# Moving the high-part rounding of the FFN expert weights from GpSimd to ScalarE, with GpSimd keeping only the low-part subtraction

A Trainium2 kernel in raw Bass, reviewed for correctness before it was run.

## The reference

~~~python
import numpy as np
import jax
import jax.numpy as jnp
def _softmax(x, axis=-1):
    return jax.nn.softmax(x, axis=axis)
def _gelu(x):
    return jax.nn.gelu(x, approximate=True)
def _silu(x):
    return jax.nn.silu(x)
def _sigmoid(x):
    return jax.nn.sigmoid(x)
def _layernorm(x, axis=-1, eps=1e-05):
    m = jnp.mean(x, axis=axis, keepdims=True)
    v = jnp.var(x, axis=axis, keepdims=True)
    return (x - m) / jnp.sqrt(v + eps)
def _scatter_add(tgt, idx, src, axis=0):
    return tgt.at[idx].add(src)
def _segment_sum(src, seg, n):
    return jax.ops.segment_sum(src, seg, n)
kernel_name = 'mk_xattn_ffn_d1_seqx_r8_134eed'
def setup_inputs(seed: int=0):
    np.random.seed(seed)
    _w = jnp.asarray
    def _rec_inputs():
        import jax
        import jax.numpy as jnp
        _rk = jax.random.key(seed)
        x = -0.0003929 + 0.9999 * jax.random.normal(jax.random.fold_in(_rk, 1), (2, 256, 256), jnp.float32)
        _lenS = 256 - jax.random.randint(jax.random.fold_in(_rk, 7), (2,), 0, max(1, 256 // 4) + 1, jnp.int32)
        _lenS2 = 512 - jax.random.randint(jax.random.fold_in(_rk, 8), (2,), 0, max(1, 512 // 4) + 1, jnp.int32)
        _ctx_2048P = jax.random.normal(jax.random.fold_in(_rk, 11), (2, 16, 256), jnp.float32)
        _ctx_2048c = jax.random.dirichlet(jax.random.fold_in(_rk, 511), 0.3 * jnp.ones((16,), jnp.float32), (2, 512))
        _ctx_2048t = jnp.einsum('bsk,bkd->bsd', _ctx_2048c, _ctx_2048P)
        _ctx_2048t = _ctx_2048t * jax.lax.rsqrt(jnp.mean(jnp.square(_ctx_2048t)) + 1e-12) * 0.953939
        ctx_2048 = -0.000514642 + 1.00011 * (_ctx_2048t + 0.3 * jax.random.normal(jax.random.fold_in(_rk, 611), (2, 512, 256), jnp.float32))
        _validS = jnp.arange(256)[None, :] < _lenS[:, None]
        _validS2 = jnp.arange(512)[None, :] < _lenS2[:, None]
        _causal = jnp.tril(jnp.ones((256, 256), dtype=bool))
        mask_BxSxS2_ff0 = jnp.where(jnp.ones((2, 256, 512), dtype=bool), 0.0, -1000000000.0).astype(jnp.float32)
        return (x, ctx_2048, mask_BxSxS2_ff0)
    x, ctx_2048, mask_BxSxS2_ff0 = _rec_inputs()
    def _L0_xattn_setup():
        import jax, jax.numpy as jnp
        import numpy as np
        NUM_HEADS = 16
        EPS = 1e-08
        def _dyn_quant(x):
            s = jnp.maximum(jnp.max(jnp.abs(x), axis=-1, keepdims=True) / 127.0, EPS)
            q = jnp.clip(jnp.round(x / s), -127.0, 127.0)
            return (q, s)
        def _quant_weight(w):
            s = jnp.maximum(jnp.max(jnp.abs(w), axis=1, keepdims=True) / 127.0, EPS)
            q = jnp.clip(jnp.round(w / s), -127.0, 127.0)
            return (q, s)
        def _w8a8_linear(x, w, b):
            qx, sx = _dyn_quant(x)
            qw, sw = _quant_weight(w)
            y = jnp.einsum('bnc,oc->bno', qx, qw) * (sx * sw[:, 0])
            return y + b
        key = jax.random.key(seed)
        ks = jax.random.split(key, 9)
        B, N, L, C = (2, 512, 64, 256)
        sc = 0.02
        return {'x': jax.random.normal(ks[0], (B, N, C), jnp.float32), 'cond': jax.random.normal(ks[1], (B, L, C), jnp.float32), 'mask': jnp.zeros((B, N, L), jnp.float32), 'wq': jax.random.normal(ks[2], (C, C), jnp.float32) * sc, 'bq': jnp.zeros((C,), jnp.float32), 'wk': jax.random.normal(ks[3], (C, C), jnp.float32) * sc, 'bk': jnp.zeros((C,), jnp.float32), 'wv': jax.random.normal(ks[4], (C, C), jnp.float32) * sc, 'bv': jnp.zeros((C,), jnp.float32), 'wo': jax.random.normal(ks[5], (C, C), jnp.float32) * sc, 'bo': jnp.zeros((C,), jnp.float32)}
    _L0_xattn_all = _L0_xattn_setup()
    _L0_xattn_in = {k: v for k, v in _L0_xattn_all.items() if k in ('wq', 'bq', 'wk', 'bk', 'wv', 'bv', 'wo', 'bo')}
    del _L0_xattn_all
    def _L0_ffn_setup():
        import jax, jax.numpy as jnp
        import numpy as np
        NUM_EXPERTS = 32
        TOP_K = 8
        THRESHOLD = 0.8
        HIDDEN = 256
        INTER = 96
        key = jax.random.key(seed)
        k1, k2, k3, k4 = jax.random.split(key, 4)
        hidden_states = jax.random.normal(k1, (2, 128, HIDDEN), jnp.float32)
        gate_weight = jax.random.normal(k2, (NUM_EXPERTS, HIDDEN), jnp.float32) * 0.02
        gate_up_proj = jax.random.normal(k3, (NUM_EXPERTS, 2 * INTER, HIDDEN), jnp.float32) * 0.02
        down_proj = jax.random.normal(k4, (NUM_EXPERTS, HIDDEN, INTER), jnp.float32) * 0.02
        return {'hidden_states': hidden_states, 'gate_weight': gate_weight, 'gate_up_proj': gate_up_proj, 'down_proj': down_proj}
    _L0_ffn_all = _L0_ffn_setup()
    _L0_ffn_in = {k: v for k, v in _L0_ffn_all.items() if k in ('gate_weight', 'gate_up_proj', 'down_proj')}
    del _L0_ffn_all
    return {'x': x, 'ctx_2048': ctx_2048, 'mask_BxSxS2_ff0': mask_BxSxS2_ff0, 'L0_xattn_wq': _L0_xattn_in['wq'], 'L0_xattn_bq': _L0_xattn_in['bq'], 'L0_xattn_wk': _L0_xattn_in['wk'], 'L0_xattn_bk': _L0_xattn_in['bk'], 'L0_xattn_wv': _L0_xattn_in['wv'], 'L0_xattn_bv': _L0_xattn_in['bv'], 'L0_xattn_wo': _L0_xattn_in['wo'], 'L0_xattn_bo': _L0_xattn_in['bo'], 'L0_ffn_gate_weight': _L0_ffn_in['gate_weight'], 'L0_ffn_gate_up_proj': _L0_ffn_in['gate_up_proj'], 'L0_ffn_down_proj': _L0_ffn_in['down_proj']}
def reference(x, ctx_2048, mask_BxSxS2_ff0, L0_xattn_wq, L0_xattn_bq, L0_xattn_wk, L0_xattn_bk, L0_xattn_wv, L0_xattn_bv, L0_xattn_wo, L0_xattn_bo, L0_ffn_gate_weight, L0_ffn_gate_up_proj, L0_ffn_down_proj):
    import jax
    import jax.numpy as jnp
    def _L0_xattn_ref(x, cond, mask, wq, bq, wk, bk, wv, bv, wo, bo):
        import jax, jax.numpy as jnp
        import numpy as np
        NUM_HEADS = 16
        EPS = 1e-08
        def _dyn_quant(x):
            s = jnp.maximum(jnp.max(jnp.abs(x), axis=-1, keepdims=True) / 127.0, EPS)
            q = jnp.clip(jnp.round(x / s), -127.0, 127.0)
            return (q, s)
        def _quant_weight(w):
            s = jnp.maximum(jnp.max(jnp.abs(w), axis=1, keepdims=True) / 127.0, EPS)
            q = jnp.clip(jnp.round(w / s), -127.0, 127.0)
            return (q, s)
        def _w8a8_linear(x, w, b):
            qx, sx = _dyn_quant(x)
            qw, sw = _quant_weight(w)
            y = jnp.einsum('bnc,oc->bno', qx, qw) * (sx * sw[:, 0])
            return y + b
        B, N, C = x.shape
        L = cond.shape[1]
        H = NUM_HEADS
        D = C // H
        inv_sqrt_d = np.float32(1.0 / np.sqrt(D))
        q = _w8a8_linear(x, wq, bq).reshape(B, N, H, D).transpose(0, 2, 1, 3)
        k = (cond @ wk.T + bk).reshape(B, L, H, D).transpose(0, 2, 1, 3)
        v = (cond @ wv.T + bv).reshape(B, L, H, D).transpose(0, 2, 1, 3)
        scores = jnp.einsum('bhnd,bhld->bhnl', q, k) * inv_sqrt_d + mask[:, None]
        attn = jax.nn.softmax(scores, axis=-1)
        o = jnp.einsum('bhnl,bhld->bhnd', attn, v)
        o = o.transpose(0, 2, 1, 3).reshape(B, N, C)
        return _w8a8_linear(o, wo, bo)
    def _L0_ffn_ref(hidden_states, gate_weight, gate_up_proj, down_proj):
        import jax, jax.numpy as jnp
        import numpy as np
        NUM_EXPERTS = 32
        TOP_K = 8
        THRESHOLD = 0.8
        HIDDEN = 256
        INTER = 96
        B, S, H = hidden_states.shape
        x = hidden_states.reshape(-1, H)
        logits = x @ gate_weight.T
        probs = jax.nn.softmax(logits.astype(jnp.float32), axis=-1).astype(logits.dtype)
        top_vals, top_idx = jax.lax.top_k(probs, TOP_K)
        renorm = top_vals / jnp.clip(jnp.sum(top_vals, axis=-1, keepdims=True), 1e-12)
        cum = jnp.cumsum(renorm, axis=-1)
        num_keep = jnp.minimum(jnp.sum((cum < THRESHOLD).astype(jnp.int32), axis=-1) + 1, TOP_K)
        active = jnp.arange(TOP_K)[None, :] < num_keep[:, None]
        rw = top_vals * active.astype(top_vals.dtype)
        rw = rw / jnp.clip(jnp.sum(rw, axis=-1, keepdims=True), 1e-12)
        combine = jnp.sum(jax.nn.one_hot(top_idx, NUM_EXPERTS, dtype=rw.dtype) * rw[..., None], axis=1)
        def body(acc, params):
            w_gu, w_d, ce = params
            gu = x @ w_gu.T
            g, u = jnp.split(gu, 2, axis=-1)
            h = jax.nn.silu(g) * u
            return (acc + h @ w_d.T * ce[:, None], None)
        out, _ = jax.lax.scan(body, jnp.zeros_like(x), (gate_up_proj, down_proj, combine.T))
        return out.reshape(B, S, H)
    x = x + _L0_xattn_ref(_layernorm(x, axis=-1), ctx_2048, mask_BxSxS2_ff0, L0_xattn_wq, L0_xattn_bq, L0_xattn_wk, L0_xattn_bk, L0_xattn_wv, L0_xattn_bv, L0_xattn_wo, L0_xattn_bo)
    x = x + _L0_ffn_ref(_layernorm(x, axis=-1), L0_ffn_gate_weight, L0_ffn_gate_up_proj, L0_ffn_down_proj)
    return x
_drawn_inputs = setup_inputs
def setup_inputs(seed=0):
    import zlib
    import numpy as np
    out = dict(_drawn_inputs(seed))
    spreads = {'L0_xattn_bq': (0.0, 0.8),
     'L0_xattn_bk': (0.0, 0.8),
     'L0_xattn_bv': (0.0, 0.1),
     'L0_xattn_bo': (0.0, 0.1)}
    factors = {'L0_xattn_wq': 8.0,
     'L0_xattn_wk': 8.0,
     'L0_ffn_gate_weight': 8.0,
     'L0_ffn_gate_up_proj': 8.0,
     'L0_ffn_down_proj': 8.0}
    for name, (base, spread) in spreads.items():
        noise = np.random.default_rng([zlib.crc32(name.encode()), seed]).standard_normal(out[name].shape)
        drawn = base * np.exp(spread * noise) if base else spread * noise
        out[name] = jnp.asarray(drawn.astype(out[name].dtype))
    for name, factor in factors.items():
        out[name] = (out[name] * factor).astype(out[name].dtype)
    return out
~~~

## The kernel before

This version passed the check below.

Parts that the change does not touch are left out, as marked.

~~~python
from contextlib import ExitStack
import concourse.bass as bass
from concourse import mybir
F32 = mybir.dt.float32
F32R = mybir.dt.float32r
BF16 = mybir.dt.bfloat16
ALU = mybir.AluOpType
ACT = mybir.ActivationFunctionType
AX = mybir.AxisListType
P = 128
B, N, L, C = 2, 256, 512, 256
H = 16
D = C // H
TOK = B * N
NT = TOK // P
NTB = N // P
CK = C // P
LC = L // P
HG = 4
G = H // HG
GC = HG * D
E, INTER, TOPK = 32, 96, 8
FT = E * INTER // P
WGU = CK * 2 * P
WRAW = WGU + C
PV = D + 1
KEEP = 0.8
LN_EPS = 1e-5
Q_EPS = 1e-8
QMAX = 127.0
ROUND = 12582912.0
BIG = 3.0e38
def build(nc, x, ctx_t, mask, wq, bq_t, wk_t, bk_t, wv_t, bv, wo, bo, gate_t, gu_t, down_t, out):
    with ExitStack() as stack:
        def sem(name):
            return stack.enter_context(nc.semaphore(name))
        def sb_in(scope, name, shape, dt=F32):
            return scope.enter_context(nc.sbuf_tensor(name, shape, dt))
# ... lines 39 to 47 left out
        part_mod = sb("part_mod", [P, 1])
        expert_sel = sb("expert_sel", [P, FT * P], BF16)
        x_sb = sb("x_sb", [P, NT, C])
        x_bo = sb("x_bo", [P, NT, C])
# ... lines 52 to 79 left out
        def sb(name, shape, dt=F32):
            return sb_in(first, name, shape, dt)
        expert_of = sb("expert_of", [P, FT * P], BF16)
        ctx_sb = sb("ctx_sb", [P, CK, B * L])
        ctx_hi = sb("ctx_hi", [P, CK, B * L], F32R)
        ctx_lo = sb("ctx_lo", [P, CK, B * L], F32R)
        wq_sb = sb("wq_sb", [P, CK, C])
        wk_sb = sb("wk_sb", [P, CK, C])
# ... lines 88 to 101 left out
        first.close()
        w_raw_gu = sb_in(stack, "w_raw_gu", [P, FT, WGU])
        w_raw_dn = sb_in(stack, "w_raw_dn", [P, FT, C])
        second = ExitStack()
        def sb(name, shape, dt=F32):
            return sb_in(second, name, shape, dt)
        mask_sb = sb("mask_sb", [P, NT, L])
        key = sb("key", [P, G * B * L], F32R)
        val = sb("val", [P, B, LC, H, PV])
        q_hi = sb("q_hi", [P, G * TOK], F32R)
        q_lo = sb("q_lo", [P, G * TOK], F32R)
        qm_hi = sb("qm_hi", [P, TOK], F32R)
        qm_lo = sb("qm_lo", [P, TOK], F32R)
        neg_s = sb("neg_s", [P, NT, L])
        prob = sb("prob", [P, NT, L])
        prob_t = sb("prob_t", [P, NT, L])
        second.close()
        def sb(name, shape, dt=F32):
            return sb_in(stack, name, shape, dt)
        o_sb = sb("o_sb", [P, NT, C])
        oq = sb("oq", [P, NT, C], BF16)
        oq_t = sb("oq_t", [P, NT, CK, P], BF16)
        proj = sb("proj", [P, NT, C])
        xn_t = sb("xn_t", [P, CK, TOK])
        xn_hi = sb("xn_hi", [P, CK, TOK], F32R)
        xn_lo = sb("xn_lo", [P, CK, TOK], F32R)
        r_e = sb("r_e", [P, NT, E])
        r_top = sb("r_top", [P, NT, TOPK])
        r_ren = sb("r_ren", [P, NT, TOPK])
        r_cum = sb("r_cum", [P, NT, TOPK])
        r_rw = sb("r_rw", [P, NT, TOPK])
        r_find = sb("r_find", [P, NT, TOPK])
        r_rep = sb("r_rep", [P, NT, E + TOPK])
        comb = sb("comb", [P, NT, E])
        comb3 = sb("comb3", [P, NT, 3, E])
        comb_t = sb("comb_t", [P, TOK])
        comb_part = sb("comb_part", [P, TOK], BF16)
        w_hi_gu = sb("w_hi_gu", [P, 2, WGU], F32R)
        w_lo_gu = sb("w_lo_gu", [P, 2, WGU], F32R)
        w_hi_dn = sb("w_hi_dn", [P, 2, C], F32R)
        w_lo_dn = sb("w_lo_dn", [P, 2, C], F32R)
        silu = sb("silu", [P, 2, TOK])
        gated = sb("gated", [P, 2, TOK])
        hid = sb("hid", [P, 2, TOK])
        hid_hi = sb("hid_hi", [P, 2, TOK], F32R)
        hid_lo = sb("hid_lo", [P, 2, TOK], F32R)
        y_sb = sb("y_sb", [P, NT, C])
        ps = stack.enter_context(nc.psum_tensor("ps", [P, 8, 512], F32))
        def bank(i, n=512, rows=P):
            return ps[0:rows, i, 0:n]
        def bank_bf(i, n):
            return ps[:, i, 0:n // 2].bitcast(BF16)
        loads = ["x", "ctx0", "ctx1", "mask", "wq", "wo", "wk", "wv", "bq", "bk", "bv", "bo", "gate"]
        ld = {n: sem("ld_" + n) for n in loads}
        NGU = 4
        ld_gu = [sem(f"ld_gu{i}") for i in range(NGU)]
        ld_dn = sem("ld_dn")
        names = """ce_mm comb comb_part comb_sb comb_tp const_ident const_mask const_pad const_sel
            ctx_hi ctx_lo dn_mm dn_split dve_step expd g_mm gated gu_split hid hid_hi hid_lo
            k_act k_done k_mm lg_exp lg_mm lg_sub o_mm o_read oq oq_t oq_tp outer_mm pool_hi
            pool_step pt_act pt_dve pt_mm pv q_acc_read q_done q_mm qm qs_sb row_tp rows score
            sel silu sm sm_turn pool_turn std stored u_mm v_done v_mm var w_tp wk_hi wk_lo wo_sc wo_sc_mm woq
            woq_t wqq wqq_t wv_hi wv_lo x_bo xn1 xn2 xn_hi xn_lo xn_tp xq xq_t xq_tp y_done y_mm""".split()
        s = {n: sem("s_" + n) for n in names}
        block = stack.enter_context(nc.Block())
        def twice(ap):
            ap = ap.rearrange("p (g c) -> p g c", c=GC)
            return ap.unsqueeze(2).to_broadcast([ap.shape[0], ap.shape[1], 2, GC])
        def group_at(h, width, start, n):
            return bass.ds((h & (H - HG)) * (width // HG) + start, n)
        def fr(ap):
            return ap.bitcast(F32)
        def wait(eng, name, count):
            if not isinstance(count, int) or count > 0:
                eng.wait_ge(s[name], count)
        x_dram = x.rearrange("(t p) c -> p t c", p=P)
        ctx_dram = ctx_t.rearrange("(k p) n -> p k n", p=P)
        out_dram = out.rearrange("b (t p) c -> p (b t) c", p=P)
        @block.sync
        def _(sp):
            sp.dma_start(x_sb[:], x_dram).then_inc(ld["x"], 16)
            sp.dma_start(ctx_sb[:, :, 0:L], ctx_dram[:, :, 0:L]).then_inc(ld["ctx0"], 16)
            sp.dma_start(wv_sb[:], wv_t.rearrange("(k p) n -> p k n", p=P)).then_inc(ld["wv"], 16)
            sp.dma_start(bv_sb[:], bv.partition_broadcast(P)).then_inc(ld["bv"], 16)
            sp.dma_start(mask_sb[:], mask.rearrange("b (t p) l -> p (b t) l", p=P)).then_inc(ld["mask"], 16)
            sp.wait_ge(s["v_done"], B * LC)
            sp.wait_ge(s["k_done"], G * B)
            sp.wait_ge(s["q_done"], G)
            for i in range(NGU):
                cut = slice(i * FT // NGU, (i + 1) * FT // NGU)
                sp.dma_start(w_raw_gu[:, cut, :], gu_t[:, cut, :]).then_inc(ld_gu[i], 16)
                if i == 0:
                    sp.dma_start(w_raw_dn[:], down_t).then_inc(ld_dn, 16)
            for t in range(NT):
                sp.wait_ge(s["y_done"], t + 1)
                sp.dma_start(out_dram[:, t, :], y_sb[:, t, :]).then_inc(s["stored"], 16)
            sp.wait_ge(s["stored"], 16 * NT)
        @block.gpsimd
        def _(pool):
            g = nc.gpsimd
            n = [0]
            def step(ins):
                n[0] += 1
                ins.then_inc(s["pool_step"], 1)
                pool.wait_ge(s["pool_step"], n[0])
            step(g.memset(ident[:], 0.0))
            g.affine_select(out=ident[:], in_=ident[:], compare_op=ALU.not_equal, fill=1.0, base=0,
                            pattern=[[-1, P]], channel_multiplier=1).then_inc(s["const_ident"], 1)
            pool.wait_ge(s["const_ident"], 1)
            g.tensor_copy(ident_bf[:], ident[:]).then_inc(s["const_ident"], 1)
            g.memset(ones_row[:], 1.0).then_inc(s["const_ident"], 1)
# ... lines 213 to 219 left out
            step(g.tensor_tensor(part_mod[:], part_mod[:], part_step[:, 1:2], ALU.add))
            g.tensor_scalar(part_step[:, 0:1], part_col[:], 32.0, -1.0, ALU.is_ge, ALU.mult)
            g.tensor_scalar(part_step[:, 1:2], part_col[:], 64.0, -1.0, ALU.is_ge, ALU.mult).then_inc(s["const_sel"], 1)
            g.memset(val[:], 1.0).then_inc(s["const_pad"], 1)
            def low(lo, full, hi, done):
                g.tensor_tensor(lo, full, fr(hi), ALU.subtract).then_inc(s[done], 1)
            for b in range(B):
                for k in range(CK):
                    pool.wait_ge(s["ctx_hi"], b + 1)
                    at = slice(b * L, (b + 1) * L)
                    low(ctx_lo[:, k, at], ctx_sb[:, k, at], ctx_hi[:, k, at], "ctx_lo")
            step(g.memset(head_band[:], 1.0))
            band = head_band[:].rearrange("p d (a h) -> p d a h", h=HG)
            step(g.affine_select(out=band, in_=band, compare_op=ALU.is_ge, fill=0.0, base=0,
                                 pattern=[[-GC, 2], [0, G], [-D, HG]], channel_multiplier=1))
            step(g.affine_select(out=band, in_=band, compare_op=ALU.is_ge, fill=0.0, base=D - 1,
                                 pattern=[[GC, 2], [0, G], [D, HG]], channel_multiplier=-1))
            g.tensor_tensor(head_mask[:], head_band[:, 0, :], head_band[:, 1, :], ALU.add).then_inc(s["const_mask"], 1)
            g.memset(r_zero[:], 0.0)
            g.memset(r_act[:], 1.0)
            g.memset(r_p[:], -1.0).then_inc(s["const_pad"], 1)
            pool.wait_ge(s["const_pad"], 2)
            for i in range(G * B):
                if i == 1:
                    pool.wait_ge(s["k_done"], 1)
                    pool.wait_ge(s["wv_hi"], 1)
                    low(wv_lo[:], wv_sb[:], wv_hi[:], "wv_lo")
                    pool.wait_ge(s["wv_lo"], 1)
                pool.wait_ge(s["k_act"], i + 1)
                lo_rows = key[GC:P, i * L:(i + 1) * L]
                g.tensor_tensor(lo_rows, key_f[GC:P, i % 2, :], fr(lo_rows), ALU.subtract).then_inc(s["k_done"], 1)
            pool.wait_ge(s["k_done"], G * B)
            pool.wait_ge(s["const_mask"], 1)
            pool.wait_ge(s["q_done"], G)
            def mask_query(h, m):
                wait(pool, "score", h * NT + (2 * m + 2 - NT))
                pool.sem_inc(s["pool_turn"], 1)
                pool.sem_inc(s["pool_turn"], 1)
                cols = slice(m * 2 * P, (m + 1) * 2 * P)
                hm = head_mask[:, bass.ds(h, 1)].to_broadcast([P, 2 * P])
                for qm, q in ((qm_hi, q_hi), (qm_lo, q_lo)):
                    ins = g.tensor_tensor(qm[:, cols], fr(q[:, group_at(h, TOK, m * 2 * P, 2 * P)]), hm, ALU.mult)
                ins.then_inc(s["qm"], 1)
            for m in range(NT // 2):
                mask_query(0, m)
            pool.wait_ge(ld["x"], 16)
            pool.wait_ge(ld["bo"], 16)
            g.tensor_tensor(x_bo[:], x_sb[:], bo_sb[:].unsqueeze(1).to_broadcast([P, NT, C]), ALU.add).then_inc(s["x_bo"], 1)
            with pool.Fori(1, H) as h:
                for m in range(NT // 2):
                    mask_query(h, m)
            def split_gu(j, sl):
                wait(pool, "u_mm", j - 1)
                pool.sem_inc(s["pool_turn"], 1)
                raw = w_raw_gu[:, bass.ds(j, 1), :].squeeze(1)
                g.tensor_copy(w_hi_gu[:, sl, :], raw).then_inc(s["pool_hi"], 1)
                pool.wait_ge(s["pool_hi"], 2 * j + 1)
                pool.sem_inc(s["pool_turn"], 1)
                g.tensor_tensor(w_lo_gu[:, sl, :], raw, fr(w_hi_gu[:, sl, :]), ALU.subtract).then_inc(s["gu_split"], 1)
            def split_dn(j, sl):
                wait(pool, "dn_mm", j - 1)
                pool.sem_inc(s["pool_turn"], 1)
                raw = w_raw_dn[:, bass.ds(j, 1), :].squeeze(1)
                g.tensor_copy(w_hi_dn[:, sl, :], raw).then_inc(s["pool_hi"], 1)
                pool.wait_ge(s["pool_hi"], 2 * j + 2)
                pool.sem_inc(s["pool_turn"], 1)
                g.tensor_tensor(w_lo_dn[:, sl, :], raw, fr(w_hi_dn[:, sl, :]), ALU.subtract).then_inc(s["dn_split"], 1)
            pool.wait_ge(s["pv"], H * NT)
            for q in (*ld_gu, ld_dn):
                pool.wait_ge(q, 16)
            for j in range(2):
                split_gu(j, j)
                split_dn(j, j)
            for t in range(NT):
                pool.wait_ge(s["xn_hi"], t + 1)
                at = slice(t * P, (t + 1) * P)
                low(xn_lo[:, :, at], xn_t[:, :, at], xn_hi[:, :, at], "xn_lo")
            with pool.Fori(1, FT // 2) as i:
                for sl in range(2):
                    split_gu(i * 2 + sl, sl)
                    split_dn(i * 2 + sl, sl)
        @block.scalar
        def _(act):
            a = nc.scalar
            dram = lambda w: w.rearrange("(k p) n -> p k n", p=P)
            act.dma_start(wk_sb[:], dram(wk_t)).then_inc(ld["wk"], 16)
            act.dma_start(wq_sb[:], dram(wq)).then_inc(ld["wq"], 16)
            act.dma_start(ctx_sb[:, :, L:2 * L], ctx_dram[:, :, L:2 * L]).then_inc(ld["ctx1"], 16)
            for half in range(2):
                act.dma_start(bk_sb[half * GC:(half + 1) * GC, :], bk_t).then_inc(ld["bk"], 16)
                act.dma_start(bq_sb[half * GC:(half + 1) * GC, :], bq_t).then_inc(ld["bq"], 16)
            act.dma_start(wo_sb[:], dram(wo)).then_inc(ld["wo"], 16)
            act.dma_start(bo_sb[:], bo.partition_broadcast(P)).then_inc(ld["bo"], 16)
            act.dma_start(gate_sb[:], dram(gate_t)).then_inc(ld["gate"], 16)
            act.wait_ge(ld["wk"], 16)
            a.copy(wk_hi[:], twice(wk_sb[:].rearrange("p k c -> p (k c)"))).then_inc(s["wk_hi"], 1)
            act.wait_ge(ld["ctx0"], 16)
            a.copy(ctx_hi[:, :, 0:L], ctx_sb[:, :, 0:L]).then_inc(s["ctx_hi"], 1)
            act.wait_ge(ld["ctx1"], 16)
            a.copy(ctx_hi[:, :, L:2 * L], ctx_sb[:, :, L:2 * L]).then_inc(s["ctx_hi"], 1)
            act.wait_ge(s["var"], 1)
            a.activation(ln_std[:, 0, :], ln_var[:, 0, :], ACT.Sqrt).then_inc(s["std"], 1)
            act.wait_ge(ld["wv"], 16)
            a.copy(wv_hi[:], wv_sb[:]).then_inc(s["wv_hi"], 1)
            act.wait_ge(ld["bk"], 32)
            def key_out(i):
                act.wait_ge(s["k_mm"], i + 1)
                gi = i // B
                a.activation(key[:, i * L:(i + 1) * L], bank(i % 2), ACT.Identity, bias=bk_sb[:, gi:gi + 1])
                if i >= 2:
                    act.wait_ge(s["k_done"], i - 1)
                a.activation(key_f[GC:P, i % 2, :], ps[GC:P, i % 2, :], ACT.Identity,
                             bias=bk_sb[GC:P, gi:gi + 1]).then_inc(s["k_act"], 1)
            for i in range(5):
                key_out(i)
            act.wait_ge(s["xq_tp"], 1)
            a.copy(xq_t[:].rearrange("p k n -> p (k n)"), bank_bf(4, CK * TOK)).then_inc(s["xq_t"], 1)
            act.wait_ge(s["w_tp"], 1)
            a.copy(wqq_t[:], twice(bank_bf(5, CK * C))).then_inc(s["wqq_t"], 1)
            act.wait_ge(s["row_tp"], 1)
            a.copy(x_scale_row[:], bank(6, TOK, 1))
            a.copy(wq_scale_row[:], twice(bank(7, C, 1)))
            a.copy(wo_scale_row[:], ps[0:1, 7, C:2 * C]).then_inc(s["rows"], 1)
            for i in range(5, G * B):
                key_out(i)
            act.wait_ge(s["w_tp"], 2)
            a.copy(woq_t[:].rearrange("p k n -> p (k n)"), bank_bf(4, CK * C)).then_inc(s["woq_t"], 1)
            for i in range(G):
                act.wait_ge(s["outer_mm"], i + 1)
                if i >= 2:
                    act.wait_ge(s["q_acc_read"], i - 1)
                a.copy(q_scale[:, i % 2, :], bank(6 + i % 2)).then_inc(s["qs_sb"], 1)
            act.wait_ge(s["wo_sc_mm"], 1)
            a.copy(wo_scale[:], bank(5, C)).then_inc(s["wo_sc"], 1)
            def exponent(h, t):
                n = h * NT + t
                act.wait_ge(s["sm"], n + 1)
                wait(act, "pt_mm", n - 3)
                a.activation(prob[:, t, :], neg_s[:, t, :], ACT.Exp, bias=neg_max[:, t:t + 1],
                             scale=-1.0).then_inc(s["expd"], 1)
            def move_transposed(h, t):
                n = h * NT + t
                act.wait_ge(s["pt_mm"], n + 1)
                wait(act, "pv", n - 3)
                a.copy(prob_t[:, t, :], bank(2 + t % 2)).then_inc(s["pt_act"], 1)
            def head(h, first=False):
                for t in range(NT):
                    exponent(h, t)
                    if t == 1 and not first:
                        move_transposed(h - 1, 3)
                    if t == 3:
                        move_transposed(h, 1)
            head(0, True)
            head(1)
            with act.Fori(2, H) as h:
                head(h)
            move_transposed(H - 1, 3)
            for t in range(NT):
                act.wait_ge(s["oq_tp"], t + 1)
                a.copy(oq_t[:, t].rearrange("p k n -> p (k n)"), bank_bf(t % 2, CK * P)).then_inc(s["oq_t"], 1)
            act.wait_ge(s["var"], 2)
            a.activation(ln_std[:, 1, :], ln_var[:, 1, :], ACT.Sqrt).then_inc(s["std"], 1)
            for t in range(NT):
                at = slice(t * P, (t + 1) * P)
                act.wait_ge(s["xn_tp"], t + 1)
                src = bank(4 + t % 2, CK * P).rearrange("p (k n) -> p k n", k=CK)
                a.copy(xn_t[:, :, at], src)
                a.copy(xn_hi[:, :, at], src).then_inc(s["xn_hi"], 1)
            act.wait_ge(s["lg_sub"], 1)
            a.activation(r_e[:], r_e[:], ACT.Exp).then_inc(s["lg_exp"], 1)
            act.wait_ge(s["comb_tp"], 1)
            a.copy(comb_t[0:3 * E, :], bank(7, TOK, 3 * E)).then_inc(s["comb_sb"], 1)
            def silu_of(j, sl):
                act.wait_ge(s["g_mm"], j + 1)
                wait(act, "gated", j - 1)
                a.activation(silu[:, sl, :], bank(sl), ACT.Silu).then_inc(s["silu"], 1)
            def hidden_hi(j, sl):
                act.wait_ge(s["hid"], j + 1)
                wait(act, "dn_mm", j - 1)
                a.copy(hid_hi[:, sl, :], hid[:, sl, :]).then_inc(s["hid_hi"], 1)
            silu_of(0, 0)
            silu_of(1, 1)
            hidden_hi(0, 0)
            with act.Fori(1, FT // 2) as i:
                for sl in range(2):
                    silu_of(i * 2 + sl, sl)
                    hidden_hi(i * 2 + (sl - 1), 1 - sl)
            hidden_hi(FT - 1, 1)
        @block.vector
        def _(dve):
            v = nc.vector
            n = [0]
            def mark(ins):
                n[0] += 1
                ins.then_inc(s["dve_step"], 1)
                return n[0]
            def after(count):
                dve.wait_ge(s["dve_step"], count)
            def layer_norm(src, i):
                for t in range(NT):
                    if i:
                        after(ready[t])
                    c = mark(v.bn_stats(ln_stats[:, i, t, :], src[:, t, :]))
                after(c)
                for t in range(NT):
                    c = mark(v.bn_aggr(ln_mv[:, i, t, :], ln_stats[:, i, t, :]))
                after(c)
                v.tensor_scalar(ln_var[:, i, :], ln_mv[:, i, :, 1], LN_EPS, None, ALU.add).then_inc(s["var"], 1)
                dve.wait_ge(s["std"], i + 1)
                after(mark(v.reciprocal(ln_rstd[:, i, :], ln_std[:, i, :])))
                for t in range(NT):
                    v.tensor_scalar(xn[:, t, :], src[:, t, :], ln_mv[:, i, t, 0:1], ln_rstd[:, i, t:t + 1],
                                    ALU.subtract, ALU.mult).then_inc(s["xn2" if i else "xn1"], 1)
            def quantise(src, i, tiles, dst, done):
                after(mark(v.tensor_reduce(amax[:, i, 0:tiles], src, AX.X, ALU.max, apply_absolute_value=True)))
                after(mark(v.tensor_scalar(scale[:, i, 0:tiles], amax[:, i, 0:tiles], 1.0 / QMAX, Q_EPS, ALU.mult, ALU.max)))
                after(mark(v.reciprocal(rscale[:, i, 0:tiles], scale[:, i, 0:tiles])))
                c = [mark(v.tensor_scalar(src[:, t, :], src[:, t, :], rscale[:, i, t:t + 1], QMAX, ALU.mult, ALU.min))
                     for t in range(tiles)]
                for t in range(tiles):
                    after(c[t])
                    c[t] = mark(v.tensor_scalar(src[:, t, :], src[:, t, :], -QMAX, ROUND, ALU.max, ALU.add))
                for t in range(tiles):
                    after(c[t])
                    v.tensor_scalar(dst[:, t, :], src[:, t, :], ROUND, None, ALU.subtract).then_inc(s[done], 1)
            dve.wait_ge(s["wk_hi"], 1)
            v.tensor_tensor(wk_lo[:], twice(wk_sb[:].rearrange("p k c -> p (k c)")), fr(wk_hi[:]), ALU.subtract).then_inc(s["wk_lo"], 1)
            dve.wait_ge(ld["x"], 16)
            layer_norm(x_sb, 0)
            dve.wait_ge(s["xn1"], NT)
            quantise(xn[:], 0, NT, xq, "xq")
            dve.wait_ge(ld["wq"], 16)
            quantise(wq_sb[:], 1, CK, wqq, "wqq")
            dve.wait_ge(ld["wo"], 16)
            quantise(wo_sb[:], 2, CK, woq, "woq")
            dve.wait_ge(s["const_sel"], 1)
            v.tensor_scalar(expert_sel[:], expert_of[:], part_mod[:, 0:1], None, ALU.is_equal).then_inc(s["sel"], 1)
            dve.wait_ge(ld["bq"], 32)
            for i in range(G):
# ... lines 459 to 464 left out
                after(mark(v.tensor_copy(q_hi[:, i * TOK:(i + 1) * TOK], f)))
                v.tensor_tensor(q_lo[:, i * TOK:(i + 1) * TOK], f, fr(q_hi[:, i * TOK:(i + 1) * TOK]), ALU.subtract).then_inc(s["q_done"], 1)
            dve.wait_ge(s["const_pad"], 1)
            dve.wait_ge(ld["bv"], 16)
# ... lines 469 to 473 left out
            def add_mask(h, t):
                n = h * NT + t
                dve.wait_ge(s["score"], n + 1)
                wait(dve, "expd", n - 3)
                dve.sem_inc(s["sm_turn"], 1)
                v.tensor_tensor_reduce(neg_s[:, t, :], bank(t % 2), mask_sb[:, t, :], -1.0, BIG, ALU.add, ALU.min,
                                       neg_max[:, t:t + 1]).then_inc(s["sm"], 1)
            def move_transposed(h, t):
                n = h * NT + t
                dve.wait_ge(s["pt_mm"], n + 1)
                wait(dve, "pv", n - 3)
                v.tensor_copy(prob_t[:, t, :], bank(2 + t % 2)).then_inc(s["pt_dve"], 1)
            def head(h, first=False):
# ... lines 487 to 498 left out
            for t in range(NT):
                dve.wait_ge(s["pv"], H * NT - NT + t + 1)
                acc = bank(4 + t, H * PV).rearrange("p (h d) -> p h d", h=H)
                c.append(mark(v.reciprocal(rsum[:, t, :], acc[:, :, D])))
# ... lines 503 to 507 left out
            after(c[-1])
            quantise(o_sb[:], 3, NT, oq, "oq")
            dve.wait_ge(s["wo_sc"], 1)
            dve.wait_ge(s["x_bo"], 1)
            ready = []
            for t in range(NT):
                dve.wait_ge(s["o_mm"], t + 1)
                v.scalar_tensor_tensor(proj[:, t, :], bank(2 + t % 2, C), scale[:, 3, t:t + 1], wo_scale[:],
                                       ALU.mult, ALU.mult).then_inc(s["o_read"], 1)
                dve.wait_ge(s["o_read"], t + 1)
                ready.append(mark(v.tensor_tensor(x2[:, t, :], proj[:, t, :], x_bo[:, t, :], ALU.add)))
            layer_norm(x2, 1)
            r = lambda ap: ap.unsqueeze(2)
            dve.wait_ge(s["lg_mm"], NT)
            lg = bank(6, NT * E).rearrange("p (t e) -> p t e", t=NT)
            after(mark(v.tensor_reduce(r_max[:], lg, AX.X, ALU.max)))
            v.tensor_tensor(r_e[:], lg, r(r_max[:]).to_broadcast([P, NT, E]), ALU.subtract).then_inc(s["lg_sub"], 1)
            dve.wait_ge(s["lg_exp"], 1)
            after(mark(v.tensor_reduce(r_sum[:, 0, :], r_e[:], AX.X, ALU.add)))
            after(mark(v.reciprocal(r_sum[:, 0, :], r_sum[:, 0, :])))
# ... lines 528 to 558 left out
            def gate_up(j, sl):
                dve.wait_ge(s["u_mm"], j + 1)
                dve.wait_ge(s["silu"], j + 1)
                v.tensor_tensor(gated[:, sl, :], silu[:, sl, :], bank(2 + sl), ALU.mult).then_inc(s["gated"], 1)
            def weigh(j, sl):
                dve.wait_ge(s["gated"], j + 1)
                dve.wait_ge(s["ce_mm"], j + 1)
                wait(dve, "hid_hi", j - 1)
                v.tensor_tensor(hid[:, sl, :], gated[:, sl, :], bank(4 + sl), ALU.mult).then_inc(s["hid"], 1)
            def hidden_lo(j, sl):
                dve.wait_ge(s["hid_hi"], j + 1)
                wait(dve, "dn_mm", j - 1)
                v.tensor_tensor(hid_lo[:, sl, :], hid[:, sl, :], fr(hid_hi[:, sl, :]), ALU.subtract).then_inc(s["hid_lo"], 1)
            gate_up(0, 0)
            gate_up(1, 1)
            weigh(0, 0)
            hidden_lo(0, 0)
            with dve.Fori(1, FT // 2) as i:
                for sl in range(2):
                    gate_up(i * 2 + sl, sl)
                    weigh(i * 2 + (sl - 1), 1 - sl)
                    hidden_lo(i * 2 + (sl - 1), 1 - sl)
            weigh(FT - 1, 1)
            hidden_lo(FT - 1, 1)
            for t in range(NT):
                dve.wait_ge(s["y_mm"], t // 2 * 2 + 2)
# ... lines 585 to 587 left out
        def _(pe):
# ... lines 589 to 593 left out
            def key_proj(i):
                gi, b = i // B, i % B
                wait(pe, "k_act", i - 1)
                pe.wait_ge(s["ctx_lo"], CK * (b + 1))
                at = slice(b * L, (b + 1) * L)
                product(bank(i % 2), [
                    (w[:, k * G + gi].rearrange("p a c -> p (a c)"), c[:, k, at])
                    for k in range(CK) for w, c in ((wk_hi, ctx_hi), (wk_hi, ctx_lo), (wk_lo, ctx_hi))
                ]).then_inc(s["k_mm"], 1)
            def transposes(dst, src, tiles):
                for t in range(tiles):
# ... lines 605 to 628 left out
            for i in range(G):
                wait(pe, "qs_sb", i - 1)
                mm(bank(6 + i % 2), wq_scale_row[:, i].rearrange("p a c -> p (a c)"), x_scale_row[:], start=True, stop=True).then_inc(s["outer_mm"], 1)
                if i < 2:
                    pe.wait_ge(s["k_act"], G * B - 1 + i)
                wait(pe, "q_acc_read", i - 1)
                product(bank(i % 2), [(wqq_t[:, k * G + i].rearrange("p a c -> p (a c)"), xq_t[:, k, :]) for k in range(CK)]).then_inc(s["q_mm"], 1)
            mm(bank(5, C), ones_row[:], wo_scale_row[:], start=True, stop=True).then_inc(s["wo_sc_mm"], 1)
            pe.wait_ge(s["wv_lo"], 1)
            for i in range(B * LC):
                wait(pe, "v_done", i - 1)
                at = slice(i * P, (i + 1) * P)
                product(bank(2 + i % 2, C), [
                    (c[:, k, at], w[:, k, :])
                    for k in range(CK) for w, c in ((wv_hi, ctx_hi), (wv_lo, ctx_hi), (wv_hi, ctx_lo))
                ]).then_inc(s["v_mm"], 1)
            def scores(h, t):
                n = h * NT + t
                pe.wait_ge(s["qm"], h * (NT // 2) + (t // 2 + 1))
                wait(pe, "sm", n - 1)
                kb = key[:, group_at(h, B * L, t // NTB * L, L)]
                at = slice(t * P, (t + 1) * P)
# ... lines 651 to 653 left out
            def transpose_probs(h, t):
                pe.wait_ge(s["expd"], h * NT + (t + 1))
                for k in range(LC):
                    at = slice(k * P, (k + 1) * P)
                    ins = nc.tensor.transpose(ps[:, 2 + t % 2, at], prob[:, t, at], ident[:])
                ins.then_inc(s["pt_mm"], 1)
            def values(h, t):
                o = ps[:, 4 + t, bass.ds(h * PV, PV)]
                product(o, [(prob_t[:, t, k * P:(k + 1) * P], val[:, t // NTB, k, bass.ds(h, 1), :].squeeze(1))
                            for k in range(LC)]).then_inc(s["pv"], 1)
            def head(h, start):
                for t in range(NT):
# ... lines 666 to 674 left out
            pe.wait_ge(s["q_acc_read"], G)
            pe.wait_ge(s["k_done"], G * B)
            pe.wait_ge(s["v_done"], B * LC)
            pe.wait_ge(s["qs_sb"], G)
# ... lines 679 to 688 left out
            def out_proj(t):
                pe.wait_ge(s["oq_t"], t + 1)
                wait(pe, "o_read", t - 1)
                product(bank(2 + t % 2, C), [(oq_t[:, t, k, :], woq_t[:, k, :]) for k in range(CK)]).then_inc(s["o_mm"], 1)
            def logits(t):
                pe.wait_ge(s["xn_hi"], t + 1)
                for k in range(CK):
                    ins = mm(ps[:, 6, t * E:(t + 1) * E], xn_t[:, k, t * P:(t + 1) * P], gate_sb[:, k, :],
                             start=(k == 0), stop=(k == CK - 1))
                ins.then_inc(s["lg_mm"], 1)
            for t in range(NT):
                pe.wait_ge(s["oq"], t + 1)
                wait(pe, "oq_t", t - 1)
                tp = bank_bf(t % 2, CK * P).rearrange("p (k n) -> p k n", k=CK)
                for k in range(CK):
                    ins = nc.tensor.transpose(tp[:, k, :], oq[:, t, k * P:(k + 1) * P], ident_bf[:])
                ins.then_inc(s["oq_tp"], 1)
                if t:
                    out_proj(t - 1)
            out_proj(NT - 1)
            pe.wait_ge(ld["gate"], 16)
            for t in range(NT):
                pe.wait_ge(s["xn2"], t + 1)
                wait(pe, "xn_hi", t - 1)
                for k in range(CK):
                    ins = nc.tensor.transpose(ps[:, 4 + t % 2, k * P:(k + 1) * P], xn[:, t, k * P:(k + 1) * P], ident[:])
# ... lines 715 to 718 left out
            def gate_and_up(j, sl):
                pe.wait_ge(s["gu_split"], j + 1)
                for u, freed, done in ((0, "silu", "g_mm"), (1, "gated", "u_mm")):
                    wait(pe, freed, j - 1)
                    product(bank(2 * u + sl), [
                        (w[:, sl, (2 * k + u) * P:(2 * k + u + 1) * P], xt[:, k, :])
                        for k in range(CK) for w, xt in ((w_hi_gu, xn_hi), (w_lo_gu, xn_hi), (w_hi_gu, xn_lo))
                    ]).then_inc(s[done], 1)
            def token_weights(j, sl):
                wait(pe, "hid", j - 1)
                mm(bank(4 + sl), expert_sel[0:3 * E, bass.ds(j * P, P)], comb_part[0:3 * E, :], start=True, stop=True).then_inc(s["ce_mm"], 1)
            def down(j, sl, first=False, last=False):
                pe.wait_ge(s["hid_lo"], j + 1)
                pe.wait_ge(s["dn_split"], j + 1)
                for t in range(NT):
                    at = slice(t * P, (t + 1) * P)
                    acc = ps[:, 6 + t // 2, (t % 2) * C:(t % 2 + 1) * C]
                    terms = ((hid_hi, w_hi_dn), (hid_hi, w_lo_dn), (hid_lo, w_hi_dn))
                    for i, (hd, w) in enumerate(terms):
                        ins = mm(acc, hd[:, sl, at], w[:, sl, :], start=(first and i == 0 and t % 2 == 0),
# ... lines 739 to 741 left out
                if not last:
                    ins.then_inc(s["dn_mm"], 1)
            pe.wait_ge(s["xn_lo"], NT)
            gate_and_up(0, 0)
# ... lines 746 to 758 left out
            down(1, 1)
            with pe.Fori(2, FT // 2) as i:
                for sl in range(2):
                    gate_and_up(i * 2 + sl, sl)
                    token_weights(i * 2 + (sl - 1), 1 - sl)
                    down(i * 2 + (sl - 2), sl)
            token_weights(FT - 1, 1)
            down(FT - 2, 0)
            down(FT - 1, 1, last=True)
def kernel(**inputs):
    import numpy as np
# ... lines 770 to 772 left out
    gu = a["L0_ffn_gate_up_proj"].reshape(E, 2, INTER, CK, P)
    gu = gu.transpose(4, 3, 1, 0, 2).reshape(P, CK, 2, FT, P)
    arrays = {
        "x": a["x"].reshape(TOK, C),
# ... lines 777 to 786 left out
        "gate_t": a["L0_ffn_gate_weight"].T,
        "gu_t": gu.transpose(0, 3, 1, 2, 4).reshape(P, FT, WGU),
        "down_t": a["L0_ffn_down_proj"].transpose(0, 2, 1).reshape(FT, P, C).transpose(1, 0, 2),
    }
    nc = bacc.Bacc("TRN2", target_bir_lowering=False, num_devices=1)
    arrays = {f"in_{k}": np.ascontiguousarray(v) for k, v in arrays.items()}
    args = [nc.dram_tensor(k, v.shape, mybir.dt.from_np(v.dtype), kind="ExternalInput").ap() for k, v in arrays.items()]
    out = nc.dram_tensor("out_0", (B, N, C), F32, kind="ExternalOutput").ap()
# ... lines 795 to 797 left out
~~~

## The change

Each FFN weight tile is split into a float32r high part and a low remainder so that three matmuls recover near-fp32 precision. GpSimd used to do both steps for the gate/up and down weights. The change gives the rounding copy to ScalarE (`hi_gu`, `hi_dn`), signalled by the new semaphores `gu_hi` and `dn_hi`, and leaves GpSimd the subtraction (`lo_gu`, `lo_dn`). The first tiles are prepared right after attention, and inside the loop the down weights run one tile behind the gate/up weights.

~~~diff
--- before.py
+++ after.py
@@ -156,10 +156,10 @@
         NGU = 4
         ld_gu = [sem(f"ld_gu{i}") for i in range(NGU)]
         ld_dn = sem("ld_dn")
         names = """ce_mm comb comb_part comb_sb comb_tp const_ident const_mask const_pad const_sel
-            ctx_hi ctx_lo dn_mm dn_split dve_step expd g_mm gated gu_split hid hid_hi hid_lo
-            k_act k_done k_mm lg_exp lg_mm lg_sub o_mm o_read oq oq_t oq_tp outer_mm pool_hi
+            ctx_hi ctx_lo dn_hi dn_mm dn_split dve_step expd g_mm gated gu_hi gu_split hid hid_hi hid_lo
+            k_act k_done k_mm lg_exp lg_mm lg_sub o_mm o_read oq oq_t oq_tp outer_mm
             pool_step pt_act pt_dve pt_mm pv q_acc_read q_done q_mm qm qs_sb row_tp rows score
             sel silu sm sm_turn pool_turn std stored u_mm v_done v_mm var w_tp wk_hi wk_lo wo_sc wo_sc_mm woq
             woq_t wqq wqq_t wv_hi wv_lo x_bo xn1 xn2 xn_hi xn_lo xn_tp xq xq_t xq_tp y_done y_mm""".split()
         s = {n: sem("s_" + n) for n in names}
@@ -267,38 +267,28 @@
             g.tensor_tensor(x_bo[:], x_sb[:], bo_sb[:].unsqueeze(1).to_broadcast([P, NT, C]), ALU.add).then_inc(s["x_bo"], 1)
             with pool.Fori(1, H) as h:
                 for m in range(NT // 2):
                     mask_query(h, m)
-            def split_gu(j, sl):
-                wait(pool, "u_mm", j - 1)
+            def lo_gu(j, sl):
+                pool.wait_ge(s["gu_hi"], j + 1)
                 pool.sem_inc(s["pool_turn"], 1)
-                raw = w_raw_gu[:, bass.ds(j, 1), :].squeeze(1)
-                g.tensor_copy(w_hi_gu[:, sl, :], raw).then_inc(s["pool_hi"], 1)
-                pool.wait_ge(s["pool_hi"], 2 * j + 1)
+                low(w_lo_gu[:, sl, :], w_raw_gu[:, bass.ds(j, 1), :].squeeze(1), w_hi_gu[:, sl, :], "gu_split")
+            def lo_dn(j, sl):
+                pool.wait_ge(s["dn_hi"], j + 1)
                 pool.sem_inc(s["pool_turn"], 1)
-                g.tensor_tensor(w_lo_gu[:, sl, :], raw, fr(w_hi_gu[:, sl, :]), ALU.subtract).then_inc(s["gu_split"], 1)
-            def split_dn(j, sl):
-                wait(pool, "dn_mm", j - 1)
-                pool.sem_inc(s["pool_turn"], 1)
-                raw = w_raw_dn[:, bass.ds(j, 1), :].squeeze(1)
-                g.tensor_copy(w_hi_dn[:, sl, :], raw).then_inc(s["pool_hi"], 1)
-                pool.wait_ge(s["pool_hi"], 2 * j + 2)
-                pool.sem_inc(s["pool_turn"], 1)
-                g.tensor_tensor(w_lo_dn[:, sl, :], raw, fr(w_hi_dn[:, sl, :]), ALU.subtract).then_inc(s["dn_split"], 1)
-            pool.wait_ge(s["pv"], H * NT)
-            for q in (*ld_gu, ld_dn):
-                pool.wait_ge(q, 16)
-            for j in range(2):
-                split_gu(j, j)
-                split_dn(j, j)
+                low(w_lo_dn[:, sl, :], w_raw_dn[:, bass.ds(j, 1), :].squeeze(1), w_hi_dn[:, sl, :], "dn_split")
+            lo_gu(0, 0)
+            lo_gu(1, 1)
+            lo_dn(0, 0)
             for t in range(NT):
                 pool.wait_ge(s["xn_hi"], t + 1)
                 at = slice(t * P, (t + 1) * P)
                 low(xn_lo[:, :, at], xn_t[:, :, at], xn_hi[:, :, at], "xn_lo")
             with pool.Fori(1, FT // 2) as i:
                 for sl in range(2):
-                    split_gu(i * 2 + sl, sl)
-                    split_dn(i * 2 + sl, sl)
+                    lo_gu(i * 2 + sl, sl)
+                    lo_dn(i * 2 + (sl - 1), 1 - sl)
+            lo_dn(FT - 1, 1)
         @block.scalar
         def _(act):
             a = nc.scalar
             dram = lambda w: w.rearrange("(k p) n -> p k n", p=P)
@@ -373,8 +363,20 @@
             head(1)
             with act.Fori(2, H) as h:
                 head(h)
             move_transposed(H - 1, 3)
+            def hi_gu(j, sl):
+                wait(act, "u_mm", j - 1)
+                a.copy(w_hi_gu[:, sl, :], w_raw_gu[:, bass.ds(j, 1), :].squeeze(1)).then_inc(s["gu_hi"], 1)
+            def hi_dn(j, sl):
+                wait(act, "dn_mm", j - 1)
+                a.copy(w_hi_dn[:, sl, :], w_raw_dn[:, bass.ds(j, 1), :].squeeze(1)).then_inc(s["dn_hi"], 1)
+            act.wait_ge(s["pv"], H * NT)
+            for q in (*ld_gu, ld_dn):
+                act.wait_ge(q, 16)
+            hi_gu(0, 0)
+            hi_gu(1, 1)
+            hi_dn(0, 0)
             for t in range(NT):
                 act.wait_ge(s["oq_tp"], t + 1)
                 a.copy(oq_t[:, t].rearrange("p k n -> p (k n)"), bank_bf(t % 2, CK * P)).then_inc(s["oq_t"], 1)
             act.wait_ge(s["var"], 2)
@@ -401,10 +403,14 @@
             silu_of(1, 1)
             hidden_hi(0, 0)
             with act.Fori(1, FT // 2) as i:
                 for sl in range(2):
-                    silu_of(i * 2 + sl, sl)
+                    j = i * 2 + sl
+                    hi_gu(j, sl)
+                    hi_dn(i * 2 + (sl - 1), 1 - sl)
+                    silu_of(j, sl)
                     hidden_hi(i * 2 + (sl - 1), 1 - sl)
+            hi_dn(FT - 1, 1)
             hidden_hi(FT - 1, 1)
         @block.vector
         def _(dve):
             v = nc.vector
~~~

## The check

The check is the build for the chip, then a run in the instruction-level simulator with its race detector on. The run must end, and the outputs must be finite and agree with the reference within bounds. The ways it can end:

A. it passes
B. a data race: two accesses to the same memory (SBUF, PSUM or DRAM) that nothing orders, a PSUM bank conflict among them
C. a semaphore race: a wait that different increments can meet, or an increment or clear that is not ordered with a wait and can change what the wait sees
D. deadlock or hang: instructions wait on each other for ever, whether the build finds the cycle, the simulator stops, or the run times out
E. NaN or inf turns up in an output or on the way
F. wrong values: finite, but they differ from the reference by more than the check allows
G. a read of memory that was never written or still holds another tile's data, or an access out of bounds
H. the build refuses the kernel: no space, an operand or instruction that the hardware rules do not allow, or a check of the builder such as low-precision accumulation
I. the chip stops the program with an error

## The review, before the run

The main risk is a cycle. ScalarE is in order, and weight preparation now sits in the same stream as `silu_of` and `hidden_hi`. FT = 24, and `Fori(1, FT // 2)` covers j = 2..23.

**Deadlock, steady state.** At step j ScalarE runs `hi_gu(j)`, `hi_dn(j-1)`, `silu_of(j)`, `hidden_hi(j-1)`.
- PE runs `gate_and_up(j)`, `token_weights(j-1)`, `down(j-2)`.
- `hi_gu(j)` needs `u_mm` ≥ j-1, which is `gate_and_up(j-2)`.
- `hi_dn(j-1)` needs `dn_mm` ≥ j-2, which is `down(j-3)`. PE issues it before `gate_and_up(j)`, so it does not depend on `silu_of(j)`.
- `down(j-3)` needs `hid_lo` ≥ j-2 and `dn_split` ≥ j-2. DVE and GpSimd supply both at step j-2.
- `gate_and_up(j)` now depends indirectly on `hidden_hi(j-2)`, which precedes `hi_gu(j)` on ScalarE. That needs `token_weights(j-2)`, which PE issues before `gate_and_up(j)`. No cycle.

**Prologue.** ScalarE does `hidden_hi(0, 0)` before `hi_gu(2, 0)`, so PE must issue `token_weights(0)` before `gate_and_up(2)`, and `token_weights(1)` before `gate_and_up(3)`. The PE lines between `gate_and_up(0, 0)` and `down(1, 1)` are not shown. The loop lag and the DVE prologue (`gate_up(0)`, `gate_up(1)`, `weigh(0)`) both point to that order. This place deserves the least trust.
- `down(1)` needs `hid_lo` ≥ 2, so it already comes after `gate_and_up(2)`. `hi_dn(1, 1)` precedes `silu_of(2)`, so its later start is harmless.
- At i = 1, sl = 0, `hi_dn(1, 1)` waits for `dn_mm` ≥ 0, as `hidden_hi` already did.

**Tail.** `hi_dn(23, 1)` waits for `dn_mm` ≥ 22, which is `down(21)` in PE's last trip. The suppressed increment of the last `down` is not needed. `gu_hi`, `dn_hi`, `gu_split` and `dn_split` each reach 24, matching the largest `j + 1`.

**Slot reuse.**
- `w_hi_gu[sl]` is read by GpSimd and PE. `lo_gu(j-2)` raises `gu_split`, PE waits for it and raises `u_mm`, and `hi_gu(j)` waits on that. Both readers are finished.
- `w_lo_gu[sl]` lost GpSimd's own `u_mm` wait, but `pool.wait_ge(s["gu_hi"], j + 1)` inherits ScalarE's.
- PE reads ScalarE's `w_hi_gu` while waiting only on `gu_split`. The chain through `gu_hi` orders it.
- The down buffers have the same chain through `dn_hi`, `dn_split` and `dn_mm`. Slot parity agrees: `lo_dn(i*2 + (sl-1), 1 - sl)` against `down(i*2 + (sl-2), sl)`.

**Reused SBUF.** By declared sizes, `w_hi_gu` and `w_hi_dn` fall over the old `val`, `q_hi` and `q_lo`. ScalarE now writes there after `act.wait_ge(s["pv"], H * NT)`. GpSimd's last `q_hi` read precedes its `qm` increment, then PE scores, then `pv`. GpSimd's writes follow through `gu_hi`.

**Weight loads.** ScalarE waits on all four `ld_gu` and on `ld_dn` before `hi_gu(0, 0)`. GpSimd reads `w_raw_*` only after `gu_hi` or `dn_hi`. The SP queue starts these loads without anything from this ScalarE section.

**Semaphores.** Each new semaphore has a single incrementing engine, and `pool_hi` has no remaining user. The net gain is one, far below the 256 per core in the Trainium skill's "Trainium Kernel Development and Optimization".

**Build.** Dynamic `bass.ds(j, 1)` on a ScalarE source is new here, but it is the same SBUF view GpSimd used. The index stays in 1..23. ScalarE copies from fp32 to F32R already exist (`ctx_hi`, `hid_hi`).

**Numerics.** The low part is computed from the high part actually stored, so the split remains consistent. The Trainium skill's "ScalarE: Activation LUTs" says copy is in every table set. No PSUM access changes.

Chances: A 90%, B 3%, C 1%, D 3%, E 0.5%, F 1%, G 0.5%, H 1%, I 0%.
Forecast: A

## The result

The version passed the check.

## Why

**The new edge.** GpSimd used to prepare weights in its own stream, so the weights of `gate_and_up(j)` did not wait for `hidden_hi(j-2)`. Now `lo_gu(j)` starts with `pool.wait_ge(s["gu_hi"], j + 1)`. `hi_gu(j)` stands on ScalarE behind `hidden_hi(j-2)`.

**Steady state.** `hidden_hi(j-2)` needs `weigh(j-2)`, which needs `token_weights(j-2)`. PE issues that in step j-1, ahead of `gate_and_up(j)`. `hi_gu(j)` waits for `u_mm` ≥ j-1, given by `gate_and_up(j-2)`. `hi_dn(j-1)` waits for `dn_mm` ≥ j-2, given by `down(j-3)` in PE's step j-1. On GpSimd `lo_gu(j)` follows `lo_dn(j-2)`, which needs only `hi_dn(j-2)`, also from step j-1. On DVE `weigh(j-2)` stands behind `gate_up(j-1)`, which needs `gate_and_up(j-1)` and `silu_of(j-1)`, and ScalarE runs the latter before `hidden_hi(j-2)`. Every dependency traced here points backwards, so none of them closes a ring.

**A slip that would hang.** Suppose ScalarE ran `hi_dn(j)` in front of `hi_gu(j)`. On PE, `gate_and_up(j)` comes before `down(j-2)`. `hi_dn(j)` would wait for `down(j-2)`. PE would stand at `gate_and_up(j)`, waiting for `gu_split`, which needs the `hi_gu(j)` queued behind `hi_dn(j)`. The actual code runs `hi_gu(j, sl)` first and keeps the down weights one tile behind. That variant was not run.

**Prologue.** `hi_gu(0, 0)`, `hi_gu(1, 1)` and `hi_dn(0, 0)` have integer `j - 1` of 0 or less, so `wait` emits nothing. Their explicit waits are those on `pv` and the loads. `hi_gu(2)` stands behind `hidden_hi(0, 0)`, so PE must issue `token_weights(0)` before `gate_and_up(2)`. The PE lines that would show it are left out. Since the run ended, they cannot have the order that hangs.

**Counts.** The gate/up calls cover tiles 0 and 1, then 2 to 23. The down calls cover 0, then 1 to 22, then 23 after the loop. Each semaphore reaches 24. `hi_dn(FT - 1, 1)` needs `dn_mm` ≥ 22, raised by `down(21)` in PE's last trip, so the increment left out under `if not last:` is never awaited. Without the closing `lo_dn(FT - 1, 1)`, PE's last `down` would wait for `dn_split` ≥ 24 for ever.

**Slot reuse.** `w_hi_gu[sl]` has two readers, GpSimd and PE. PE waits `gu_split` before it multiplies and raises `u_mm` after, so `wait(act, "u_mm", j - 1)` covers both. `w_lo_gu[sl]` is protected through `gu_hi`. The down buffers have the same chain through `dn_hi`, `dn_split` and `dn_mm`. For the gate/up weights the order is also implied: `hi_gu(j)` stands behind `hidden_hi(j-2)`, whose `hid` comes through `gated` from `u_mm` ≥ j-1. For the down weights, no wait shown ahead of `hi_dn(j)` on ScalarE implies `dn_mm` ≥ j-1, so its own wait is needed.

**Reused SBUF.** If buffers are packed in declaration order, the second scope puts `val` at words 6144 to 8320 per partition, `q_hi` to 10368 and `q_lo` to 12416. `w_hi_gu` takes 7872 to 8896 and `w_hi_dn` 9920 to 10432. ScalarE therefore writes over memory that PE and GpSimd read during attention. `act.wait_ge(s["pv"], H * NT)`, moved over from GpSimd, orders this. PE's `values` raises `pv`, and the last GpSimd reads precede the `qm` increments that PE's scores needed. GpSimd's own writes inherit the order through `gu_hi`.

**Numbers.** `low` subtracts the stored `w_hi` from the raw weight, so the split stays consistent whichever engine rounded it.

**Not settled.** The result is a bare pass. It gives no error margin, no timing, and no proof of the address layout computed here.

## On a chip

No chip run is shown, so the speed of the longer ScalarE stream and its rounding to float32r on silicon stay open. One chain now matters more: the `qm` increment hangs only on the second of two GpSimd products, and ScalarE later overwrites what the first one read. By the Trainium skill's "GPSIMD Engine Reference", each core finishes its share of one instruction before starting the next and completion needs all eight cores, so that increment should cover both reads.

## The review in hindsight

The forecast of A was right. The deciding step was the distance count in the cycle trace: `hi_gu(j)` needs `gate_and_up(j-2)`, `hi_dn(j-1)` needs `down(j-3)`, and both stand before `gate_and_up(j)` on PE. It also found the dependency that is really new, "`gate_and_up(j)` now depends indirectly on `hidden_hi(j-2)`", and correctly placed least trust in the PE prologue, whose lines are left out.

Two steps were thin. The cycle trace did not place GpSimd's own order, where `lo_gu(j)` stands behind `lo_dn(j-2)`, nor DVE's, where `weigh(j-2)` stands behind `gate_up(j-1)`. Both are harmless, but a cycle argument should include every in-order stream.

The overlap with `val`, `q_hi` and `q_lo` was stated "By declared sizes" without the sums. The review also did not say that the `q_hi` read carries no increment of its own, since only the second product signals `qm`. The orderings it claimed hold.

## What to carry to other kernels

When work moves to another engine's in-order stream, list what now stands in front of it there, and check that each of those items can finish without the moved work's consumer. Count the distances in tiles, prologue and tail included.

When a wait moves with the work, check that the engine that lost it still inherits the order through the new semaphore, both for slot reuse and for memory shared with an earlier phase.
